# A change to a kernel

A Trainium2 kernel in raw Bass. Each change is traced through the code before it is run; then its result is given, and at the end why.

## The inputs

From the reference program:

~~~python
kernel_name = 'mk_rec_standalone_d1_rec_r8_a6b401'
~~~

The reference program's inputs, by name, type and shape:

~~~text
r_input_ids: int32 [512, 64]
L0_rec_item_emb: float32 [25001, 64]
L0_rec_pos_emb: float32 [64, 64]
L0_rec_ln1_g: float32 [2, 64]
L0_rec_ln1_b: float32 [2, 64]
L0_rec_Wq: float32 [2, 64, 64]
L0_rec_bq: float32 [2, 64]
L0_rec_Wk: float32 [2, 64, 64]
L0_rec_bk: float32 [2, 64]
L0_rec_Wv: float32 [2, 64, 64]
L0_rec_bv: float32 [2, 64]
L0_rec_ln2_g: float32 [2, 64]
L0_rec_ln2_b: float32 [2, 64]
L0_rec_W1: float32 [2, 64, 64]
L0_rec_b1: float32 [2, 64]
L0_rec_W2: float32 [2, 64, 64]
L0_rec_b2: float32 [2, 64]
L0_rec_lnf_g: float32 [64]
L0_rec_lnf_b: float32 [64]
L0_rec_out_item_emb: float32 [25000, 64]
~~~

## The kernel

This version passes the check below. Parts that the changes do not touch are left out, as marked.

~~~python
from contextlib import ExitStack
import concourse.bass as bass
from concourse import mybir
F32 = mybir.dt.float32
BF16 = mybir.dt.bfloat16
I32 = mybir.dt.int32
ALU = mybir.AluOpType
ACT = mybir.ActivationFunctionType
AX = mybir.AxisListType
P = 128
D = 64
EPS = 0.001
NEG = -2.0 ** 32
KEY_OFF = -2.0 ** 100
U = 4
J = 4
W = J * P
T = 2 * J
RSQRT_MAGIC = float(0x5F3759DF)
(VAR, VAR2, VARL, RSTD, RSTD2, RSTDL, TMP, TMP2, TMPL,
 SUM, DIF, MEAN, NMAX, ESUM, INV, XSUM, QMASK, SQ, KSUM, NST) = range(20)
ROWS = 32
# ... lines 23 to 25 left out
def build(nc, ids_tok, ids_last, item_emb, vecs, weights, pos, bv_row, ln_rows, items_t,
          ident_c, center_c, mean_c, causal_c, diag2_c, sel1_c, sel2_c, out):
    n_tiles = ids_tok.shape[1]
    STEPS = n_tiles // (U * T)
    NITEMS = items_t.shape[1]
    B = out.shape[0]
    NROW = item_emb.shape[0]
    QL = B // 2
    LC = U * J * 2
    with ExitStack() as ctx:
        def sb(name, shape, dt=F32):
            return ctx.enter_context(nc.sbuf_tensor(name, shape, dt))
        def sem(name):
            return ctx.enter_context(nc.semaphore(name))
        banks = [ctx.enter_context(nc.psum_tensor(f"bank{i}", [P, 512], F32)) for i in range(8)]
        lo, hi = banks[:4], banks[4:]
        front = banks[:4]
        spare = banks[7]
        def back(stage, u):
            if stage == 0:
                return banks[4 + u]
            return banks[4 + ((stage - 1) * U + u) % 3]
        ident = sb("ident", [P, P])
        center = sb("center", [P, P])
        mean_m = sb("mean_m", [P, P])
        causal = sb("causal", [P, D])
        diag2 = sb("diag2", [P, W])
        sel1 = sb("sel1", [U * T, U * J * P], BF16)
        sel2 = sb("sel2", [U * T, J * P], BF16)
        vec = sb("vec", [P, NVEC])
        vec8 = sb("vec8", [P, 2])
        wbd = sb("wbd", [P, NW, P])
        wmean = sb("wmean", [P, 5])
        pos2 = sb("pos2", [P, D])
        bvr = sb("bvr", [P, D])
        gain_row = sb("gain_row", [P, D])
        bias_row = sb("bias_row", [P, D])
        bv3 = sb("bv3", [P, 3, D], BF16)
        bv_rows = sb("bv_rows", [P, W], BF16)
        ones3 = sb("ones3", [3, P], BF16)
        bkrep = sb("bkrep", [P, W])
        ids_i = sb("ids_i", [P, n_tiles], I32)
        ids_f = sb("ids_f", [P, n_tiles])
        ids_n = sb("ids_n", [P, n_tiles])
        idx = sb("idx", [P, n_tiles], I32)
        idx_now = sb("idx_now", [P, U * T], I32)
        mask = sb("mask", [P, n_tiles])
        idl_i = sb("idl_i", [P, QL], I32)
        mlast = sb("mlast", [P, QL])
        emb = sb("emb", [P, U, W])
        placed_emb = sb("placed_emb", [P, U, W])
        seq = sb("seq", [P, U, W])
        seqT = sb("seqT", [P, U, W])
        KT = sb("KT", [P, U, W])
        V = sb("V", [P, U, W])
        xn = sb("xn", [P, U, W])
        xT = sb("xT", [P, U, W])
        QT = sb("QT", [P, U, W])
        att = sb("att", [P, U, W])
        PT = sb("PT", [P, U, W])
        zq = sb("zq", [P, U, W])
        xg = sb("xg", [P, U, W])
        sel1f = zq[0:U * T, :, :].rearrange("p u w -> p (u w)")
        sel2f = xg[0:U * T, 0, :]
        x2T = sb("x2T", [P, U, W])
        HT = sb("HT", [P, U, W])
        seq2T = sb("seq2T", [P, U, W])
        seq2 = sb("seq2", [P, U, W])
        stat = sb("stat", [P, U, T, 6])
        st = sb("st", [P, NST, U, T])
        koff = sb("koff", [P, U * T])
        koffT = sb("koffT", [U * T, P], BF16)
        koff2 = sb("koff2", [P, U * T])
        koffT2 = sb("koffT2", [U * T, P], BF16)
        xl = sb("xl", [P, 8, LC])
        QB = sb("QB", [P, U, ROWS])
        AB = sb("AB", [P, U, ROWS])
        s2 = sb("s2", [P, W])
        s2v = sb("s2v", [P, 4])
        PT2 = sb("PT2", [P, W])
        o2 = sb("o2", [P, P])
        XL = sb("XL", [P, QL])
        OT = sb("OT", [P, QL])
        s_const = sem("s_const")
        s_ids = sem("s_ids")
        s_zero = sem("s_zero")
        s_prep = sem("s_prep")
        s_idx = sem("s_idx")
        s_now = sem("s_now")
        s_gath = [sem(f"s_gath{u}") for u in range(U)]
        s_room = sem("s_room")
        s_raw = sem("s_raw")
        s_seq = sem("s_seq")
        s_stat = sem("s_stat")
        s_rsq = sem("s_rsq")
        s_var = sem("s_var")
        s_dif = sem("s_dif")
        s_sum = sem("s_sum")
        s_m2 = sem("s_m2")
        s_mean = sem("s_mean")
        s_shift = sem("s_shift")
        s_koff = sem("s_koff")
        s_xn = sem("s_xn")
        s_xg = sem("s_xg")
        s_xsum = sem("s_xsum")
        s_qm = sem("s_qm")
        p_seqT = sem("p_seqT")
        s_seqT = sem("s_seqT")
        p_K = sem("p_K")
        s_K = sem("s_K")
        p_V = sem("p_V")
        s_V = sem("s_V")
        p_koff = sem("p_koff")
        s_koffT = sem("s_koffT")
        p_xT = sem("p_xT")
        s_xT = sem("s_xT")
        p_Q = sem("p_Q")
        s_Q = sem("s_Q")
        p_S = sem("p_S")
        s_S = sem("s_S")
        s_max = sem("s_max")
        s_exp = sem("s_exp")
        s_rec = sem("s_rec")
        s_inv = sem("s_inv")
        s_P = sem("s_P")
        p_PT = sem("p_PT")
        s_PT = sem("s_PT")
        p_z = sem("p_z")
        s_sq = sem("s_sq")
        s_ss = sem("s_ss")
        s_var2 = sem("s_var2")
        s_zn = sem("s_zn")
        p_x2T = sem("p_x2T")
        s_x2T = sem("s_x2T")
        p_H = sem("p_H")
        s_H = sem("s_H")
        p_Y = sem("p_Y")
        s_seq2T = sem("s_seq2T")
        p_seq2 = sem("p_seq2")
        s_seq2 = sem("s_seq2")
        s_ksum2 = sem("s_ksum2")
        s_koff2 = sem("s_koff2")
        c_last = sem("c_last")
        c_pc = sem("c_pc")
        c_cen = sem("c_cen")
        c_sq = sem("c_sq")
        c_pv = sem("c_pv")
        c_var = sem("c_var")
        c_xn = sem("c_xn")
        c_x = sem("c_x")
        c_XL = sem("c_XL")
        c_pq = sem("c_pq")
        c_QB = sem("c_QB")
        c_pa = sem("c_pa")
        c_AB = sem("c_AB")
        c_pk = sem("c_pk")
        c_kT = sem("c_kT")
        c_pS = sem("c_pS")
        c_S = sem("c_S")
        c_max = sem("c_max")
        c_inv = sem("c_inv")
        c_exp = sem("c_exp")
        c_P = sem("c_P")
        c_pPT = sem("c_pPT")
        c_PT = sem("c_PT")
        c_pO = sem("c_pO")
        c_O = sem("c_O")
        c_pOT = sem("c_pOT")
        c_OT = sem("c_OT")
        za = seq[:, 0, 0:QL]
        zc = seq[:, 1, 0:QL]
        zs = seq[:, 2, 0:QL]
        zv = seq[:, 3, 0:QL]
        zr = xn[:, 0, 0:QL]
        zn = xn[:, 1, 0:QL]
        zx = xn[:, 2, 0:QL]
        zh = xn[:, 3, 0:QL]
        zy = att[:, 0, 0:QL]
        zt = x2T[:, 0, 0:QL]
        qml = att[:, 1, 0:QL]
        FT = att[:, 2, :]
        FR = att[:, 3, :]
        FM = PT[:, 0, :]
        f_hi = sb("f_hi", [P, B], BF16)
        f_mid = sb("f_mid", [P, B], BF16)
        f_hl = sb("f_hl", [P, B], BF16)
        NB = 500
        NC = 1000
        CH = NITEMS // NC
        NT = B // P
        it32 = [emb[0:D, 2 * i:2 * i + 2, :].rearrange("p a b -> p (a b)")[:, 0:NC] for i in range(2)]
        irem = xg[0:D, 0:2, :].rearrange("p a b -> p (a b)")[:, 0:NC]
        imid = sb("imid", [D, NC], BF16)
        SLOTS = 4
        ix = [sb(f"ix{i}", [P, NC], BF16) for i in range(SLOTS)]
        iy = [sb(f"iy{i}", [P, NC], BF16) for i in range(SLOTS)]
        AHEAD = 3
        FIRST = 2
        ROUNDS = (CH - FIRST - AHEAD) // SLOTS
        assert CH * NC == NITEMS and FIRST + AHEAD + ROUNDS * SLOTS == CH and CH % 2 == 1
        ost = [(KT, V, QT, HT)[i][:, 2 * k:2 * k + 2, :].rearrange("p a b -> p (a b)")[:, 0:NC]
               for k in range(2) for i in range(4)]
        e_go = sem("e_go")
        e_pe = sem("e_pe")
        e_dve = sem("e_dve")
        e_act = sem("e_act")
        e_var = sem("e_var")
        f_split = sem("f_split")
        i_load = [sem(f"i_load{i}") for i in range(2)]
        i_hi = sem("i_hi")
        i_rem = sem("i_rem")
        i_mid = sem("i_mid")
        i_hs = sem("i_hs")
        i_xy = sem("i_xy")
        i_mm = sem("i_mm")
        o_even = sem("o_even")
        o_odd = sem("o_odd")
        o_st = [sem(f"o_st{i}") for i in range(2)]
        block = ctx.enter_context(nc.Block())
        def v1(c, h=None):
            return vec[:, c:c + 1] if h is None else vec[D * h:D * h + D, c:c + 1]
        def tiles(buf, u):
            return buf[:, u, :].rearrange("p (t f) -> p t f", f=D)
        def spread(small):
            return small.unsqueeze(2).broadcast_to([P, T, D])
        n_const = [0]
        n_prep = [0]
        @block.sync
        def _(sp):
            def load(dst, src):
                sp.dma_start(dst, src).then_inc(s_const, 16)
                n_const[0] += 16
            sp.dma_start(ids_i[:, :], ids_tok).then_inc(s_ids, 16)
            for h in range(2):
                load(idl_i[D * h:D * h + D, :], ids_last[h:h + 1, :].broadcast_to([D, QL]))
            load(ident[:, :], ident_c)
            load(center[:, :], center_c)
            load(mean_m[:, :], mean_c)
            load(causal[:, :], causal_c)
            load(diag2[:, :], diag2_c)
            load(sel1f, sel1_c)
            load(sel2f, sel2_c)
            for h in range(2):
                load(vec[D * h:D * h + D, :], vecs)
                load(pos2[D * h:D * h + D, :], pos)
            load(bvr[:, :], bv_row.broadcast_to([P, D]))
            load(gain_row[:, :], ln_rows[0:1, :].broadcast_to([P, D]))
            load(bias_row[:, :], ln_rows[1:2, :].broadcast_to([P, D]))
            sp.wait_ge(s_zero, 1)
            for h in range(2):
                load(wbd[D * h:D * h + D, :, D * h:D * h + D], weights)
            def store(c, k):
                for t in range(NT):
                    sp.wait_ge(o_even, (c * NT + t) + 1)
                    sp.wait_ge(o_odd, (c * NT + t) + 1)
                    sp.dma_start(out[P * t:P * t + P, bass.ds(c * NC, NC)],
                                 ost[k * NT + t]).then_inc(o_st[k], 16)
            with sp.Fori(0, CH // 2) as c2:
                store(c2 * 2, 0)
                store(c2 * 2 + 1, 1)
            store(CH - 1, 0)
            for k in range(2):
                sp.wait_ge(o_st[k], 16 * NT * ((CH + 1 - k) // 2))
        @block.gpsimd
        def _(pool):
            pool.memset(wbd[:, :, :], 0.0).then_inc(s_zero, 1)
            pool.memset(QB[:, :, :], 0.0).then_inc(s_zero, 1)
            def gather(i, u):
                if u == 0:
                    if not isinstance(i, int) or i > 0:
                        for v in range(U):
                            pool.wait_ge(s_gath[v], i * (16 * T))
                    pool.tensor_copy(idx_now[:, :], idx[:, bass.ds(i * (U * T), U * T)]).then_inc(s_now, 1)
                    pool.wait_ge(s_now, i + 1)
                if not isinstance(i, int) or i > 0:
                    pool.wait_ge(s_raw, (i - 1) * U + u + 1)
                pool.sem_inc(s_room, 1)
                for t in range(T):
                    pool.indirect_dma_start(
                        out=emb[:, u, D * t:D * t + D], out_offset=None, in_=item_emb,
                        in_offset=bass.IndirectOffsetOnAxis(ap=idx_now[:, u * T + t:u * T + t + 1], axis=0),
                    ).then_inc(s_gath[u], 16)
            pool.wait_ge(s_idx, 1)
            pool.wait_ge(s_zero, 2)
            gain_b = gain_row[:, :].unsqueeze(1).broadcast_to([P, T, D])
            def gained(i):
                for u in range(U):
                    if not isinstance(i, int) or i > 0:
                        pool.wait_ge(s_xsum, (i - 1) * U + u + 1)
                    pool.wait_ge(s_xn, i * U + u + 1)
                    pool.tensor_tensor(tiles(xg, u), tiles(xn, u), gain_b, ALU.mult).then_inc(s_xg, 1)
            pos_b = pos2[:, :].unsqueeze(1).broadcast_to([P, T, D])
            def placed(i, u):
                if not isinstance(i, int) or i > 0:
                    pool.wait_ge(s_seq, (i - 1) * U + u + 1)
                pool.wait_ge(s_gath[u], (i + 1) * (16 * T))
                pool.tensor_tensor(tiles(placed_emb, u), tiles(emb, u), pos_b, ALU.add).then_inc(s_raw, 1)
            gather(0, 0)
            gather(0, 1)
            pool.wait_ge(s_const, n_const[0])
            placed(0, 0)
            gather(0, 2)
            placed(0, 1)
            gather(0, 3)
            placed(0, 2)
            placed(0, 3)
            gather(1, 0)
            gather(1, 1)
            gained(0)
            gather(1, 2)
            gather(1, 3)
            for u in range(U):
                placed(1, u)
            gather(2, 0)
            gather(2, 1)
            placed(2, 0)
            gained(1)
            gather(2, 2)
            placed(2, 1)
            gather(2, 3)
            placed(2, 2)
            placed(2, 3)
            for u in range(U):
                gather(3, u)
            for u in range(U):
                placed(3, u)
            gained(2)
            with pool.Fori(4, STEPS) as i:
                for u in range(U):
                    gather(i, u)
                for u in range(U):
                    placed(i, u)
                gained(i - 1)
            gained(STEPS - 1)
            def load_items(c, k, first=False):
                if not first:
                    pool.wait_ge(i_hi, c - 1)
                    pool.wait_ge(i_rem, c - 1)
                pool.dma_start(it32[k], items_t[:, bass.ds(c * NC, NC)]).then_inc(i_load[k], 16)
            pool.wait_ge(s_raw, STEPS * U)
            load_items(0, 0, True)
            load_items(1, 1, True)
            with pool.Fori(1, CH // 2) as c2:
                load_items(c2 * 2, 0)
                load_items(c2 * 2 + 1, 1)
            load_items(CH - 1, 0)
        @block.vector
        def _(dve):
            step_no = n_prep
            def prep(ins):
                step_no[0] += 1
                ins.then_inc(s_prep, 1)
                dve.wait_ge(s_prep, step_no[0])
            dve.wait_ge(s_ids, 16)
            prep(dve.tensor_copy(ids_f[:, :], ids_i[:, :]))
            prep(dve.tensor_scalar(mask[:, :], ids_f[:, :], float(NROW - 1), None, ALU.not_equal))
            prep(dve.tensor_scalar(ids_n[:, :], ids_f[:, :], 0.0, float(NROW), ALU.is_lt, ALU.mult))
            prep(dve.tensor_tensor(ids_f[:, :], ids_f[:, :], ids_n[:, :], ALU.add))
            prep(dve.tensor_scalar(ids_f[:, :], ids_f[:, :], 0.0, float(NROW - 1), ALU.max, ALU.min))
            dve.tensor_copy(idx[:, :], ids_f[:, :]).then_inc(s_idx, 1)
            dve.wait_ge(s_const, n_const[0])
            prep(dve.tensor_scalar(mlast[:, :], idl_i[:, :], float(NROW - 1), None, ALU.not_equal))
            prep(dve.tensor_copy(sel1[:, :], sel1f))
            prep(dve.tensor_copy(sel2[:, :], sel2f))
            prep(dve.tensor_scalar(vec8[:, 0:1], v1(BQ0), 0.125, None, ALU.mult))
            prep(dve.tensor_scalar(vec8[:, 1:2], v1(BQ1), 0.125, None, ALU.mult))
            for h in range(2):
                a, b = D * h, D * h + D
                blk = wbd[a:b, WV0, a:b]
                prep(dve.tensor_reduce(wmean[a:b, 0:1], blk, AX.X, ALU.add))
                prep(dve.tensor_scalar(wmean[a:b, 1:2], wmean[a:b, 0:1], 1.0 / D, None, ALU.mult))
                prep(dve.tensor_scalar(blk, blk, wmean[a:b, 1:2], None, ALU.subtract))
            prep(dve.tensor_reduce(wmean[:, 4:5], bias_row[:, :], AX.X, ALU.add))
            prep(dve.tensor_reduce(wmean[:, 2:3], bvr[:, :], AX.X, ALU.add))
            prep(dve.tensor_scalar(wmean[:, 3:4], wmean[:, 2:3], 1.0 / D, None, ALU.mult))
            prep(dve.tensor_scalar(bvr[:, :], bvr[:, :], wmean[:, 3:4], None, ALU.subtract))
            prep(dve.tensor_copy(bv3[:, 0, :], bvr[:, :]))
            prep(dve.tensor_tensor(bvr[:, :], bvr[:, :], bv3[:, 0, :], ALU.subtract))
            prep(dve.tensor_copy(bv3[:, 1, :], bvr[:, :]))
            prep(dve.tensor_tensor(bvr[:, :], bvr[:, :], bv3[:, 1, :], ALU.subtract))
            prep(dve.tensor_copy(bv3[:, 2, :], bvr[:, :]))
            rows = bv_rows[:, :].rearrange("p (t f) -> p t f", f=D)
            part = [bv3[:, k, :].unsqueeze(1).broadcast_to([P, T, D]) for k in range(3)]
            prep(dve.tensor_scalar(rows, part[0], ident[:, 0:1], None, ALU.mult))
            for k in (1, 2):
                prep(dve.scalar_tensor_tensor(out=rows, in0=part[k], scalar=ident[:, k:k + 1], in1=rows,
                                              op0=ALU.mult, op1=ALU.add))
            prep(dve.memset(ones3[:, :], 1.0))
            prep(dve.memset(bkrep[:, :], 0.0))
            prep(dve.tensor_scalar(bkrep[:, :], bkrep[:, :], v1(BK1), None, ALU.add))
            causal_b = causal[:, :].unsqueeze(1).broadcast_to([P, T, D])
            RSQRT = 11
            def rsqrt_chain(n, rows):
                k = [0]
                def step(ins):
                    k[0] += 1
                    ins.then_inc(s_rsq, 1)
                    dve.wait_ge(s_rsq, n * RSQRT + k[0])
                def rows_of(first):
                    return st[:, first + rows[0]:first + rows[1], :, :].rearrange("p k u t -> p (k u t)")
                v, y, t = rows_of(VAR), rows_of(RSTD), rows_of(TMP)
                step(dve.tensor_scalar(y.bitcast(I32), v.bitcast(I32), 1, None, ALU.logical_shift_right))
                step(dve.tensor_scalar(y.bitcast(I32), y.bitcast(I32), -1.0, RSQRT_MAGIC, ALU.mult, ALU.add))
                for _ in range(3):
                    step(dve.tensor_tensor(t, v, y, ALU.mult))
                    step(dve.scalar_tensor_tensor(out=t, in0=t, scalar=-0.5, in1=y, op0=ALU.mult, op1=ALU.mult))
                    step(dve.scalar_tensor_tensor(out=y, in0=t, scalar=1.5, in1=y, op0=ALU.add, op1=ALU.mult))
            def uses(i):
                return (0, 2, 3, 5)[i] if isinstance(i, int) and i < 4 else i + 3
            def flat(k):
                return st[:, k, :, :].rearrange("p u t -> p (u t)")
            def pre_seq(i):
                for u in range(U):
                    n = i * U + u
                    m = mask[:, bass.ds(n * T, T)]
                    if not isinstance(i, int) or i > 0:
                        dve.wait_ge(p_seqT, (i - 1) * U + u + 1)
                    dve.wait_ge(s_raw, n + 1)
                    dve.tensor_tensor(tiles(seq, u), tiles(placed_emb, u), spread(m), ALU.mult).then_inc(s_seq, 1)
            def pre_bn(i, u):
                dve.wait_ge(s_seq, i * U + u + 1)
                for t in range(T):
                    last = dve.bn_stats(stat[:, u, t, :], seq[:, u, D * t:D * t + D])
                last.then_inc(s_stat, 1)
            def pre_var(i):
                dve.wait_ge(s_stat, i * U + U)
                me, Me = stat[:, :, :, 1], stat[:, :, :, 2]
                mo, Mo = stat[:, :, :, 4], stat[:, :, :, 5]
                dve.tensor_tensor(st[:, DIF, :, :], me, mo, ALU.subtract).then_inc(s_dif, 1)
                dve.tensor_tensor(st[:, SUM, :, :], me, mo, ALU.add).then_inc(s_sum, 1)
                dve.wait_ge(s_dif, 2 * i + 1)
                dve.tensor_tensor(flat(DIF), flat(DIF), flat(DIF), ALU.mult).then_inc(s_dif, 1)
                dve.tensor_tensor(st[:, TMP, :, :], Me, Mo, ALU.add).then_inc(s_m2, 1)
                dve.wait_ge(s_sum, i + 1)
                dve.tensor_scalar(flat(MEAN), flat(SUM), 0.5, None, ALU.mult).then_inc(s_mean, 1)
                dve.wait_ge(s_dif, 2 * i + 2)
                dve.wait_ge(s_m2, 2 * i + 1)
                dve.scalar_tensor_tensor(out=flat(TMP), in0=flat(DIF), scalar=D / 4.0, in1=flat(TMP),
                                         op0=ALU.mult, op1=ALU.add).then_inc(s_m2, 1)
                dve.wait_ge(s_m2, 2 * i + 2)
                dve.tensor_scalar(flat(VAR), flat(TMP), 1.0 / D, EPS, ALU.mult, ALU.add).then_inc(s_var, 1)
                dve.wait_ge(s_var, i + 1)
            def pre_norm(i):
                dve.wait_ge(s_mean, i + 1)
                for u in range(U):
                    n = i * U + u
                    if not isinstance(i, int) or i > 0:
                        dve.wait_ge(p_xT, (i - 1) * U + u + 1)
                        dve.wait_ge(s_xg, (i - 1) * U + u + 1)
                    dve.tensor_tensor(tiles(xn, u), tiles(seq, u), spread(st[:, MEAN, u, :]),
                                      ALU.subtract).then_inc(s_shift, 1)
                    dve.wait_ge(s_shift, n + 1)
                    dve.tensor_tensor(tiles(xn, u), tiles(xn, u), spread(st[:, RSTD, u, :]),
                                      ALU.mult).then_inc(s_xn, 1)
                dve.tensor_scalar(koff[:, :], flat(SUM), 0.0, KEY_OFF, ALU.is_equal, ALU.mult).then_inc(s_koff, 1)
            def front_qmask(i):
                for u in range(U):
                    dve.wait_ge(s_xg, i * U + u + 1)
                    dve.tensor_reduce(st[:, XSUM, u, :], tiles(xg, u), AX.X, ALU.add).then_inc(s_xsum, 1)
                dve.wait_ge(s_xsum, i * U + U)
                nat = st[:, XSUM, :, :].rearrange("p u (j h) -> p (u j) h", h=2)
                scl = st[:, QMASK, :, :].rearrange("p u (j s) -> p (u j) s", s=2)
                for h in range(2):
                    for s in range(2):
                        last = dve.tensor_scalar(scl[D * h:D * h + D, :, s], nat[D * s:D * s + D, :, h],
                                                 wmean[D * s:D * s + D, 4:5], 0.0, ALU.add, ALU.not_equal)
                last.then_inc(s_qm, 1)
            def front_scores(i, u):
                n = i * U + u
                dve.wait_ge(p_S, n + 1)
                if not isinstance(i, int) or i > 0:
                    dve.wait_ge(p_PT, (i - 1) * U + u + 1)
                sc = front[u][:, :].rearrange("p (t k) -> p t k", k=D)
                dve.scalar_tensor_tensor(out=tiles(att, u), in0=sc, scalar=NEG, in1=causal_b,
                                         op0=ALU.max, op1=ALU.min).then_inc(s_S, 1)
                dve.wait_ge(s_S, n + 1)
                dve.tensor_reduce(st[:, NMAX, u, :], tiles(att, u), AX.X, ALU.max,
                                  negate=True).then_inc(s_max, 1)
            def front_norm(i, u):
                n = i * U + u
                dve.wait_ge(s_exp, n + 1)
                dve.reciprocal(st[:, INV, u, :], st[:, ESUM, u, :]).then_inc(s_rec, 1)
                dve.wait_ge(s_rec, n + 1)
                dve.wait_ge(s_qm, i + 1)
                dve.tensor_tensor(st[:, INV, u, :], st[:, INV, u, :], st[:, QMASK, u, :],
                                  ALU.mult).then_inc(s_inv, 1)
                dve.wait_ge(s_inv, n + 1)
                dve.tensor_tensor(tiles(att, u), tiles(att, u), spread(st[:, INV, u, :]),
                                  ALU.mult).then_inc(s_P, 1)
            def back_square_sum(i, u):
                dve.wait_ge(s_sq, i * U + u + 1)
                dve.tensor_reduce(st[:, SQ, u, :], tiles(zq, u), AX.X, ALU.add).then_inc(s_ss, 1)
            def back_var(i):
                dve.wait_ge(s_ss, i * U + U)
                dve.tensor_scalar(flat(VAR2), flat(SQ), 1.0 / D, EPS, ALU.mult, ALU.add).then_inc(s_var2, 1)
                dve.wait_ge(s_var2, i + 1)
            def back_norm(i):
                for u in range(U):
                    z = back(0, u)[:, :].rearrange("p (t f) -> p t f", f=D)
                    dve.tensor_tensor(tiles(zq, u), z, spread(st[:, RSTD2, u, :]), ALU.mult).then_inc(s_zn, 1)
            def back_out(i, u):
                if not isinstance(i, int) or i > 0:
                    dve.wait_ge(c_pS, i)
                dve.wait_ge(p_Y, i * U + u + 1)
                dve.scalar_tensor_tensor(out=seq2T[:, u, :], in0=back(3, u)[:, :], scalar=v1(B20),
                                         in1=x2T[:, u, :], op0=ALU.add, op1=ALU.add).then_inc(s_seq2T, 1)
            def last_columns(i):
                dve.wait_ge(s_seq2T, i * U + U)
                cols = seq2T[:, :, :].rearrange("p u (c q) -> p u c q", q=D)[:, :, :, D - 1]
                dve.tensor_tensor(xl[:, 0, :].rearrange("p (u c) -> p u c", u=U), cols,
                                  mlast[:, bass.ds(i * LC, LC)].rearrange("p (u c) -> p u c", u=U),
                                  ALU.mult).then_inc(c_last, 1)
            def back_tokens(i, groups):
                for u in groups:
                    n = i * U + u
                    if not isinstance(i, int) or i > 0:
                        dve.wait_ge(c_pO, i)
                    dve.wait_ge(p_seq2, n + 1)
                    m = mask[:, bass.ds(n * T, T)]
                    dve.tensor_tensor(tiles(seq2, u), back(4, u)[:, :].rearrange("p (t f) -> p t f", f=D),
                                      spread(m), ALU.mult).then_inc(s_seq2, 1)
            def back_key_mask(i):
                for u in range(U):
                    dve.wait_ge(s_seq2, i * U + u + 1)
                    last = dve.tensor_reduce(st[:, KSUM, u, :], tiles(seq2, u), AX.X, ALU.add)
                last.then_inc(s_ksum2, 1)
                dve.wait_ge(s_ksum2, i + 1)
                dve.tensor_scalar(koff2[:, :], flat(KSUM), 0.0, KEY_OFF,
                                  ALU.is_equal, ALU.mult).then_inc(s_koff2, 1)
            def last_centre(i):
                dve.wait_ge(c_pc, i + 1)
                dve.tensor_copy(xl[:, 1, :], spare[:, 0:LC]).then_inc(c_cen, 1)
                dve.wait_ge(c_cen, i + 1)
                dve.tensor_tensor(xl[:, 2, :], xl[:, 1, :], xl[:, 1, :], ALU.mult).then_inc(c_sq, 1)
            def last_var(i):
                dve.wait_ge(c_pv, i + 1)
                dve.tensor_scalar(flat(VARL), spare[:, 0:LC], EPS, None, ALU.add).then_inc(c_var, 1)
                dve.wait_ge(c_var, i + 1)
            def last_norm(i):
                dve.tensor_tensor(xl[:, 5, :], xl[:, 1, :], flat(RSTDL), ALU.mult).then_inc(c_xn, 1)
            def last_scores(i):
                dve.wait_ge(c_pS, i + 1)
                dve.scalar_tensor_tensor(out=s2[:, :], in0=spare[:, :], scalar=NEG, in1=diag2[:, :],
                                         op0=ALU.max, op1=ALU.min).then_inc(c_S, 1)
                dve.wait_ge(c_S, i + 1)
                dve.tensor_reduce(s2v[:, 0:1], s2[:, :], AX.X, ALU.max, negate=True).then_inc(c_max, 1)
            def last_probs(i):
                dve.wait_ge(c_exp, i + 1)
                dve.reciprocal(s2v[:, 2:3], s2v[:, 1:2]).then_inc(c_inv, 1)
                dve.wait_ge(c_inv, i + 1)
                dve.tensor_scalar(s2[:, :], s2[:, :], s2v[:, 2:3], None, ALU.mult).then_inc(c_P, 1)
            def last_attended(i):
                dve.wait_ge(c_pO, i + 1)
                dve.tensor_copy(o2[:, :], spare[:, 0:P]).then_inc(c_O, 1)
            def last_store(i):
                dve.wait_ge(c_pOT, i + 1)
                src = spare[:, 0:P].rearrange("p (u m) -> p u m", u=U)
                for h in range(2):
                    a, b = D * h, D * h + D
                    last = dve.tensor_copy(OT[a:b, bass.ds(i * LC, LC)].rearrange("p (u c) -> p u c", u=U),
                                           src[a:b, :, 2 * J * h:2 * J * h + 2 * J])
                last.then_inc(c_OT, 1)
            def pre(i):
                pre_seq(i)
                for u in range(U):
                    pre_bn(i, u)
                pre_var(i)
                rsqrt_chain((0, 1, None, 4, 6)[i], (0, 1))
                pre_norm(i)
            def split(c, slot):
                dve.wait_ge(i_hi, c + 1)
                if not isinstance(c, int) or c > 0:
                    dve.wait_ge(i_xy, c)
                dve.tensor_tensor(irem, it32[0 if slot % 2 == 0 else 1], ix[slot][0:D, :],
                                  ALU.subtract).then_inc(i_rem, 1)
                dve.wait_ge(i_rem, c + 1)
                dve.tensor_copy(imid[:, :], irem).then_inc(i_mid, 1)
                dve.wait_ge(i_mid, c + 1)
                dve.tensor_copy(ix[slot][D:P, :], imid[:, :])
                dve.tensor_tensor(iy[slot][0:D, :], irem, imid[:, :], ALU.subtract).then_inc(i_xy, 1)
            EARLY, MIDDLE, LATE, ROWS_LATE = 1, 2, 3, 4
            def body(i, when, a, b, c):
                p = when == EARLY
                own = isinstance(i, int) and i == 2
                if c:
                    back_key_mask(i - 2)
# ... lines 612 to 627 left out
                if p or b or c:
                    rsqrt_chain(uses(i), (0 if p or own else 1 if b else 2, 3 if c else 2 if b else 1))
                if c:
                    last_norm(i - 2)
                if c and not b:
                    split(0, 0)
                    split(1, 1)
# ... lines 635 to 646 left out
                for u in range(U):
                    if a:
                        front_scores(i, u)
                    if u == 0 and c:
                        last_probs(i - 2)
                    if b:
                        back_out(i - 1, u)
                    if u >= 2 and a:
                        front_norm(i, u - 2)
                if b:
# ... lines 657 to 681 left out
            body(3, MIDDLE, True, True, True)
            with dve.Fori(4, STEPS - 1) as i:
                body(i, EARLY, True, True, True)
            body(STEPS - 1, False, True, True, True)
            body(STEPS, False, False, True, True)
            def drain_even(c, k, free=None):
                if free is not None:
                    dve.wait_ge(o_st[k], free)
                for t in range(NT):
                    dve.wait_ge(i_mm, c * NT * 2 + 2 * t + 1)
                    dve.tensor_copy(ost[k * NT + t][:, 0:NB], banks[2 * t][:, 0:NB]).then_inc(o_even, 1)
            body(STEPS + 1, False, False, False, True)
            def own(ins, k=[0]):
                k[0] += 1
                ins.then_inc(e_dve, 1)
                dve.wait_ge(e_dve, k[0])
            def rsqrt():
                own(dve.reciprocal(zr, zr))
                own(dve.tensor_tensor(zt, zv, zr, ALU.mult))
                own(dve.tensor_tensor(zt, zt, zr, ALU.mult))
                own(dve.tensor_scalar(zt, zt, -0.5, 1.5, ALU.mult, ALU.add))
                own(dve.tensor_tensor(zr, zr, zt, ALU.mult))
            dve.wait_ge(c_OT, STEPS)
            dve.drain().then_inc(e_go, 1)
            dve.wait_ge(e_pe, 2)
            own(dve.tensor_scalar(qml, hi[1][:, 0:QL], 0.0, None, ALU.not_equal))
            own(dve.scalar_tensor_tensor(out=za, in0=hi[0][:, 0:QL], scalar=v1(BV1), in1=qml,
                                         op0=ALU.add, op1=ALU.mult))
            own(dve.tensor_tensor(za, za, XL[:, :], ALU.add))
            dve.wait_ge(e_pe, 3)
            own(dve.tensor_copy(zc, lo[0][:, 0:QL]))
            dve.wait_ge(e_pe, 4)
            dve.tensor_scalar(zv, lo[1][:, 0:QL], EPS, None, ALU.add).then_inc(e_var, 1)
            dve.wait_ge(e_act, 2)
            rsqrt()
# ... lines 717 to 719 left out
            own(dve.scalar_tensor_tensor(out=zy, in0=lo[3][:, 0:QL], scalar=v1(B21), in1=zx,
                                         op0=ALU.add, op1=ALU.add))
            own(dve.tensor_tensor(zy, zy, mlast[:, :], ALU.mult))
            dve.wait_ge(e_pe, 7)
            own(dve.tensor_copy(zc, hi[2][:, 0:QL]))
            dve.wait_ge(e_pe, 8)
            dve.tensor_scalar(zv, hi[3][:, 0:QL], EPS, None, ALU.add).then_inc(e_var, 1)
            dve.wait_ge(e_act, 6)
            rsqrt()
# ... lines 729 to 741 left out
            for c in range(FIRST):
                split(c + AHEAD, (c + AHEAD) % SLOTS)
                drain_even(c, c)
            with dve.Fori(0, ROUNDS) as rd:
                for q in range(SLOTS):
                    c = rd * SLOTS + (FIRST + q)
# ... lines 748 to 752 left out
        def _(act):
            def front_copy(i, out, p_sem, s_sem, func=ACT.Copy, **kw):
                for u in range(U):
                    act.wait_ge(p_sem, i * U + u + 1)
                    act.activation(out[:, u, :], front[u][:, :], func, **kw).then_inc(s_sem, 1)
            def front_values(i):
                for u in range(U):
                    if not isinstance(i, int) or i > 0:
                        act.wait_ge(p_z, (i - 1) * U + u + 1)
                    act.wait_ge(p_V, i * U + u + 1)
                    act.activation(V[:, u, :], front[u][:, :], ACT.Copy).then_inc(s_V, 1)
            def front_koffT(i):
                act.wait_ge(p_koff, i + 1)
                act.activation(koffT[:, :], front[0][0:U * T, 0:P], ACT.Copy).then_inc(s_koffT, 1)
            def front_exp(i, groups):
                for u in groups:
                    act.wait_ge(s_max, i * U + u + 1)
                    for t in range(T):
                        blk = att[:, u, D * t:D * t + D]
                        last = act.activation(blk, blk, ACT.Exp, bias=st[:, NMAX, u, t:t + 1],
                                              accum_out=st[:, ESUM, u, t:t + 1])
                    last.then_inc(s_exp, 1)
            def back_copy(i, k, out, p_sem, s_sem, func, groups=range(U), **kw):
                for u in groups:
                    act.wait_ge(p_sem, i * U + u + 1)
                    act.activation(out[:, u, :], back(k, u)[:, :], func, **kw).then_inc(s_sem, 1)
            def last_keys(i):
                act.wait_ge(c_pk, i + 1)
                act.activation(koffT2[:, :], spare[0:U * T, 0:P], ACT.Copy).then_inc(c_kT, 1)
            def last_affine(i):
                act.wait_ge(c_xn, i + 1)
                act.activation(xl[:, 7, :], xl[:, 5, :], ACT.Identity, bias=v1(LN1B1),
                               scale=v1(LN1G1)).then_inc(c_x, 1)
            def last_keep(i):
                act.activation(XL[:, bass.ds(i * LC, LC)], xl[:, 5, :], ACT.Identity, bias=v1(LN1B1),
                               scale=v1(LN1G1)).then_inc(c_XL, 1)
            def last_query(i):
                act.wait_ge(c_pq, i + 1)
                for h in range(2):
                    a, b = D * h, D * h + D
                    last = act.activation(QB[a:b, :, 2 * J * h:2 * J * h + 2 * J],
                                          spare[a:b, 0:LC].rearrange("p (u c) -> p u c", u=U), ACT.Identity,
                                          bias=vec8[a:b, 1:2], scale=0.125)
                last.then_inc(c_QB, 1)
            def last_weighted(i):
                act.wait_ge(c_pa, i + 1)
                act.activation(AB[:, :, :].rearrange("p u c -> p (u c)"), spare[:, 0:P],
                               ACT.Copy).then_inc(c_AB, 1)
            def last_exp(i):
                act.wait_ge(c_max, i + 1)
                act.activation(s2[:, :], s2[:, :], ACT.Exp, bias=s2v[:, 0:1],
                               accum_out=s2v[:, 1:2]).then_inc(c_exp, 1)
            def last_turned(i):
                act.wait_ge(c_pPT, i + 1)
                act.activation(PT2[:, :], spare[:, :], ACT.Copy).then_inc(c_PT, 1)
# ... lines 808 to 843 left out
            body(1, True, True, False)
            with act.Fori(2, STEPS) as i:
                body(i, True, True, True)
            body(STEPS, False, True, True)
            def high(c, slot, loads):
                act.wait_ge(i_load[slot % 2], loads * 16)
                if not isinstance(c, int) or c >= SLOTS:
                    act.wait_ge(i_mm, (c - (SLOTS - 1)) * (2 * NT))
                act.activation(ix[slot][0:D, :], it32[slot % 2], ACT.Copy).then_inc(i_hi, 1)
                act.wait_ge(i_hi, c + 1)
                act.activation(iy[slot][D:P, :], ix[slot][0:D, :], ACT.Copy).then_inc(i_hs, 1)
            def drain_odd(c, k, free=None):
                if free is not None:
                    act.wait_ge(o_st[k], free)
                for t in range(NT):
                    act.wait_ge(i_mm, c * NT * 2 + 2 * t + 2)
                    act.activation(ost[k * NT + t][:, NB:NC], banks[2 * t + 1][:, 0:NB],
                                   ACT.Copy).then_inc(o_odd, 1)
            high(0, 0, 1)
            high(1, 1, 1)
            body(STEPS + 1, False, False, True)
            act.wait_ge(e_dve, 4)
            act.activation(zs, lo[0][:, 0:QL], ACT.Square).then_inc(e_act, 1)
# ... lines 867 to 878 left out
            for c in range(2, FIRST + AHEAD):
                high(c, c % SLOTS, c // 2 + 1)
                if c >= AHEAD:
                    drain_odd(c - AHEAD, c - AHEAD)
            with act.Fori(0, ROUNDS) as rd:
                for q in range(SLOTS):
                    c = rd * SLOTS + (FIRST + q)
# ... lines 886 to 890 left out
        def _(pe):
            def mm(o, l, r, start=True):
                return pe.matmul(o, l, r, start=start, stop=True, skip_group_check=True)
            def turn(bank, src):
                for j in range(J):
                    last = pe.transpose(bank[:, P * j:P * j + P], src[:, P * j:P * j + P], ident[:, :])
                return last
            pe.wait_ge(s_prep, n_prep[0])
            pe.wait_ge(s_const, n_const[0])
            def front_seqT(i):
                for u in range(U):
                    n = i * U + u
                    if not isinstance(i, int) or i > 0:
                        pe.wait_ge(s_PT, (i - 1) * U + u + 1)
                    pe.wait_ge(s_seq, n + 1)
                    turn(front[u], seq[:, u, :]).then_inc(p_seqT, 1)
            def front_keys(i):
                for u in range(U):
                    pe.wait_ge(s_seqT, i * U + u + 1)
                    mm(front[u][:, :], wbd[:, WK0, :], seqT[:, u, :]).then_inc(p_K, 1)
            def front_values(i):
                for u in range(U):
                    pe.wait_ge(s_K, i * U + u + 1)
                    mm(front[u][:, :], ones3[:, :], bv_rows[0:3, :])
                    for j in range(J):
                        last = mm(front[u][:, P * j:P * j + P], seqT[:, u, P * j:P * j + P], wbd[:, WV0, :], False)
                    last.then_inc(p_V, 1)
            def front_koffT(i):
                pe.wait_ge(s_V, i * U + 1)
                pe.wait_ge(s_koff, i + 1)
                pe.transpose(front[0][0:U * T, 0:P], koff[:, :], ident[:, :]).then_inc(p_koff, 1)
            def front_xT(i, groups):
                pe.wait_ge(s_koffT, i + 1)
                for u in groups:
                    n = i * U + u
                    pe.wait_ge(s_V, n + 1)
                    pe.wait_ge(s_xn, n + 1)
                    turn(front[u], xn[:, u, :]).then_inc(p_xT, 1)
            def front_query(i):
                for u in range(U):
                    pe.wait_ge(s_xT, i * U + u + 1)
                    mm(front[u][:, :], wbd[:, WQ0, :], xT[:, u, :]).then_inc(p_Q, 1)
            def front_scores(i, u):
                pe.wait_ge(s_Q, i * U + u + 1)
                for j in range(J):
                    mm(front[u][:, P * j:P * j + P], sel1[:, (u * J + j) * P:(u * J + j) * P + P],
                       koffT[:, :], j == 0)
                for h in range(2):
                    a, b = D * h, D * h + D
                    for c in range(T):
                        last = mm(front[u][a:b, D * c:D * c + D], QT[a:b, u, D * c:D * c + D],
                                  KT[a:b, u, D * c:D * c + D], False)
                last.then_inc(p_S, 1)
            def front_turn(i, groups):
                for u in groups:
                    pe.wait_ge(s_P, i * U + u + 1)
                    turn(front[u], att[:, u, :]).then_inc(p_PT, 1)
            def back_room(i, u, before, same):
                if u < U - 1:
                    pe.wait_ge(before, i * U + u + 2)
                else:
                    pe.wait_ge(same, i * U + 1)
            def back_hidden(i):
                for u in range(U):
                    back_room(i, u, s_x2T, s_H)
                    pe.wait_ge(s_x2T, i * U + u + 1)
                    mm(back(2, u)[:, :], wbd[:, W10, :], x2T[:, u, :]).then_inc(p_H, 1)
            def back_out(i, u):
                back_room(i, u, s_H, s_seq2T)
                pe.wait_ge(s_H, i * U + u + 1)
                mm(back(3, u)[:, :], wbd[:, W20, :], HT[:, u, :]).then_inc(p_Y, 1)
            def last_weighted(i):
                pe.wait_ge(c_QB, i + 1)
                mm(spare[:, 0:P], wbd[:, WKT1, :], QB[:, :, :].rearrange("p u c -> p (u c)")).then_inc(c_pa, 1)
            def last_scores(i):
                pe.wait_ge(c_kT, i + 1)
                for j in range(J):
                    mm(spare[:, P * j:P * j + P], sel2[:, P * j:P * j + P], koffT2[:, :], j == 0)
                mm(spare[:, :], QB[:, :, :].rearrange("p u c -> p (u c)"), bkrep[:, :], False)
                for u in range(U):
                    last = mm(spare[ROWS * u:ROWS * u + ROWS, :], AB[:, u, :], seq2T[:, u, :], False)
                last.then_inc(c_pS, 1)
            def last_turn(i):
                pe.wait_ge(c_P, i + 1)
                turn(spare, s2[:, :]).then_inc(c_pPT, 1)
            def last_attend(i):
                pe.wait_ge(c_PT, i + 1)
                for u in range(U):
                    for j in range(J):
                        last = mm(spare[ROWS * u:ROWS * u + ROWS, 0:P],
                                  PT2[:, P * j + ROWS * u:P * j + ROWS * u + ROWS],
                                  seq2[:, u, P * j:P * j + P], j == 0)
                last.then_inc(c_pO, 1)
            def last_back(i):
                pe.wait_ge(c_O, i + 1)
                pe.transpose(spare[:, 0:P], o2[:, :], ident[:, :]).then_inc(c_pOT, 1)
            def back_z(i):
                for u in range(U):
                    if not isinstance(i, int) or i > 0:
                        if u < U - 1:
                            pe.wait_ge(s_seq2, i * U)
                        else:
                            pe.wait_ge(c_var, i)
                    pe.wait_ge(s_PT, i * U + u + 1)
# ... lines 995 to 1002 left out
            def back_x2T(i, groups):
                for u in groups:
                    if u == U - 1:
                        pe.wait_ge(s_x2T, i * U + 1)
                    pe.wait_ge(s_zn, i * U + u + 1)
                    turn(back(1, u), zq[:, u, :]).then_inc(p_x2T, 1)
            def back_tokens(i, groups):
                for u in groups:
                    back_room(i, u, s_seq2T, s_seq2)
                    pe.wait_ge(s_seq2T, i * U + u + 1)
                    turn(back(4, u), seq2T[:, u, :]).then_inc(p_seq2, 1)
            def last_centre(i):
                if not isinstance(i, int) or i > 0:
                    pe.wait_ge(c_OT, i)
                pe.wait_ge(c_last, i + 1)
                mm(spare[:, 0:LC], center[:, :], xl[:, 0, :]).then_inc(c_pc, 1)
            def last_var(i):
                pe.wait_ge(c_sq, i + 1)
                mm(spare[:, 0:LC], mean_m[:, :], xl[:, 2, :]).then_inc(c_pv, 1)
            def last_query(i, b):
                if b:
                    pe.wait_ge(s_zn, (i + 2) * U)
                pe.wait_ge(c_x, i + 1)
                mm(spare[:, 0:LC], wbd[:, WQ1, :], xl[:, 7, :]).then_inc(c_pq, 1)
            def last_keys(i):
                pe.wait_ge(c_AB, i + 1)
                pe.wait_ge(s_koff2, i + 1)
                pe.transpose(spare[0:U * T, 0:P], koff2[:, :], ident[:, :]).then_inc(c_pk, 1)
# ... lines 1031 to 1086 left out
            body(1, True, True, False)
            with pe.Fori(2, STEPS) as i:
                body(i, True, True, True)
            body(STEPS, False, True, True)
            body(STEPS + 1, False, False, True)
            pe.wait_ge(c_OT, STEPS)
            mm(hi[0][:, 0:QL], wbd[:, WV1, :], OT[:, :]).then_inc(e_pe, 1)
            mm(hi[1][:, 0:QL], mean_m[:, :], XL[:, :]).then_inc(e_pe, 1)
# ... lines 1095 to 1107 left out
            def product(c, slot):
                pe.wait_ge(i_xy, c + 1)
                pe.wait_ge(i_hs, c + 1)
                for t in range(NT):
                    for half in range(2):
                        b = banks[2 * t + half]
                        if not isinstance(c, int) or c > 0:
                            pe.wait_ge(o_even if half == 0 else o_odd, (c - 1) * NT + t + 1)
                        xs = ix[slot][:, NB * half:NB * half + NB]
                        ys = iy[slot][:, NB * half:NB * half + NB]
# ... lines 1118 to 1121 left out
            product(0, 0)
            with pe.Fori(0, CH // SLOTS) as rd:
                for q in range(SLOTS):
                    product(rd * SLOTS + (1 + q), (1 + q) % SLOTS)
def kernel(r_input_ids, L0_rec_item_emb, L0_rec_pos_emb, L0_rec_ln1_g, L0_rec_ln1_b, L0_rec_Wq, L0_rec_bq,
           L0_rec_Wk, L0_rec_bk, L0_rec_Wv, L0_rec_bv, L0_rec_ln2_g, L0_rec_ln2_b, L0_rec_W1, L0_rec_b1,
           L0_rec_W2, L0_rec_b2, L0_rec_lnf_g, L0_rec_lnf_b, L0_rec_out_item_emb):
    import numpy as np
    import concourse.bacc as bacc
    from concourse.bass_utils import run_bass_kernel_spmd
    a = lambda x: np.ascontiguousarray(x)
# ... lines 1133 to 1181 left out
    args = [nc.dram_tensor(k, v.shape, mybir.dt.from_np(v.dtype), kind="ExternalInput").ap()
            for k, v in arrays.items()]
    out = nc.dram_tensor("scores_out", (nb, L0_rec_out_item_emb.shape[0]), F32, kind="ExternalOutput").ap()
# ... lines 1185 to 1188 left out
~~~

## The check

Each version is built for the chip and then run in the instruction-level simulator with its race detector on. The run must end, and the outputs must be finite and agree with the reference within bounds. A version can fail by a data race, a semaphore race, a deadlock, NaN or inf, wrong values, a read of memory that it has not written, or a refusal by the build. The simulator fills memory that was never written with NaN and refuses most reads of bytes that still belong to an earlier tile. The race detector takes semaphore waits and drains, with what follows from them, as order. Queue order serves between TensorE's matmuls and transposes, except in the row-tile case below; on another engine it does not order a compute instruction's write after an earlier compute instruction's read, whatever the distance. It also counts as data races, when nothing orders them, two engines on one PSUM bank and 32-partition quadrant, reads included; two matmuls from different row tiles of one tiling mode into one bank and quadrant; and two Pool instructions in which different Q7 cores both read or both write the same 16 partitions, the cores being counted from each operand's start partition. A wait on an engine's compute instruction covers its earlier compute instructions. Most reads of SBUF or PSUM bytes last written under another tensor's name are refused, padding included.

## Change 1, to the kernel above

~~~diff
--- before.py
+++ after.py
@@ -248,6 +248,9 @@
             return buf[:, u, :].rearrange("p (t f) -> p t f", f=D)
         def spread(small):
             return small.unsqueeze(2).broadcast_to([P, T, D])
+        gain_b = gain_row[:, :].unsqueeze(1).broadcast_to([P, T, D])
+        pos_b = pos2[:, :].unsqueeze(1).broadcast_to([P, T, D])
+        DVE_STEPS = 2
         n_const = [0]
         n_prep = [0]
         @block.sync
@@ -307,50 +310,39 @@
                     ).then_inc(s_gath[u], 16)
             pool.wait_ge(s_idx, 1)
             pool.wait_ge(s_zero, 2)
-            gain_b = gain_row[:, :].unsqueeze(1).broadcast_to([P, T, D])
             def gained(i):
                 for u in range(U):
                     if not isinstance(i, int) or i > 0:
                         pool.wait_ge(s_xsum, (i - 1) * U + u + 1)
                     pool.wait_ge(s_xn, i * U + u + 1)
                     pool.tensor_tensor(tiles(xg, u), tiles(xn, u), gain_b, ALU.mult).then_inc(s_xg, 1)
-            pos_b = pos2[:, :].unsqueeze(1).broadcast_to([P, T, D])
             def placed(i, u):
                 if not isinstance(i, int) or i > 0:
                     pool.wait_ge(s_seq, (i - 1) * U + u + 1)
                 pool.wait_ge(s_gath[u], (i + 1) * (16 * T))
                 pool.tensor_tensor(tiles(placed_emb, u), tiles(emb, u), pos_b, ALU.add).then_inc(s_raw, 1)
-            gather(0, 0)
-            gather(0, 1)
+            for i in range(DVE_STEPS):
+                for u in range(U):
+                    gather(i, u)
             pool.wait_ge(s_const, n_const[0])
-            placed(0, 0)
-            gather(0, 2)
-            placed(0, 1)
-            gather(0, 3)
-            placed(0, 2)
-            placed(0, 3)
-            gather(1, 0)
-            gather(1, 1)
-            gained(0)
-            gather(1, 2)
-            gather(1, 3)
             for u in range(U):
-                placed(1, u)
-            gather(2, 0)
-            gather(2, 1)
-            placed(2, 0)
-            gained(1)
-            gather(2, 2)
-            placed(2, 1)
-            gather(2, 3)
-            placed(2, 2)
-            placed(2, 3)
+                gather(2, u)
+                if u:
+                    placed(2, u - 1)
+            placed(2, U - 1)
             for u in range(U):
                 gather(3, u)
             for u in range(U):
                 placed(3, u)
+            gather(4, 0)
+            gather(4, 1)
             gained(2)
-            with pool.Fori(4, STEPS) as i:
+            gather(4, 2)
+            gather(4, 3)
+            for u in range(U):
+                placed(4, u)
+            gained(3)
+            with pool.Fori(5, STEPS) as i:
                 for u in range(U):
                     gather(i, u)
                 for u in range(U):
@@ -440,6 +432,9 @@
                     m = mask[:, bass.ds(n * T, T)]
                     if not isinstance(i, int) or i > 0:
                         dve.wait_ge(p_seqT, (i - 1) * U + u + 1)
+                    if isinstance(i, int) and i < DVE_STEPS:
+                        dve.wait_ge(s_gath[u], (i + 1) * (16 * T))
+                        dve.tensor_tensor(tiles(placed_emb, u), tiles(emb, u), pos_b, ALU.add).then_inc(s_raw, 1)
                     dve.wait_ge(s_raw, n + 1)
                     dve.tensor_tensor(tiles(seq, u), tiles(placed_emb, u), spread(m), ALU.mult).then_inc(s_seq, 1)
             def pre_bn(i, u):
@@ -480,6 +475,9 @@
                 dve.tensor_scalar(koff[:, :], flat(SUM), 0.0, KEY_OFF, ALU.is_equal, ALU.mult).then_inc(s_koff, 1)
             def front_qmask(i):
                 for u in range(U):
+                    if isinstance(i, int) and i < DVE_STEPS:
+                        dve.wait_ge(s_xn, i * U + u + 1)
+                        dve.tensor_tensor(tiles(xg, u), tiles(xn, u), gain_b, ALU.mult).then_inc(s_xg, 1)
                     dve.wait_ge(s_xg, i * U + u + 1)
                     dve.tensor_reduce(st[:, XSUM, u, :], tiles(xg, u), AX.X, ALU.add).then_inc(s_xsum, 1)
                 dve.wait_ge(s_xsum, i * U + U)
~~~

### Trace

1. Hunks in diff order.
 - Shared helpers: `gain_b` and `pos_b` become block-level views of `gain_row` and `pos2`; `DVE_STEPS = 2` is new.
 - Pool: `placed(0..1)` and `gained(0..1)` go. Steps 0 and 1 are only gathered, step 2 is gathered with `placed` one group behind, and the `Fori` starts at 5 with step 4 written out. Touches `emb`, `placed_emb`, `xg`, `idx_now`, `s_raw`, `s_xg`, `s_gath`.
 - `pre_seq`: for i of 0 and 1, Vector waits on `s_gath[u]` and does the position add, incrementing `s_raw`.
 - `front_qmask`: for i of 0 and 1, Vector does the gain multiply into `xg`, incrementing `s_xg`.

2. Operands of the new Vector instructions. `emb`, `placed_emb`, `xn`, `xg`, `pos2` and `gain_row` are all F32 SBUF tensors starting at partition 0, and the broadcast views are the ones Pool used before. Both SBUF inputs start in quadrant 0, so the Trainium skill's VectorE hang condition on inputs in different quadrants does not arise. `pos2` and `gain_row` come from Sync loads; Vector has executed `dve.wait_ge(s_const, n_const[0])` during its preparation. Legal and initialised.

3. Do `sel1f` and `sel2f` still get read before their homes are overwritten? `sel2f` lives in `xg[0:32, 0, :]`. `prep(dve.tensor_copy(sel2[:, :], sel2f))` is followed by a wait on its own `s_prep` increment, and the first Vector write to `xg` comes much later on the same queue. That wait closes it.

4. Write after read on `placed_emb` within Vector. The n = 4 add overwrites group 0, which the n = 0 multiply read. `pre_bn(0, 0)` has `dve.wait_ge(s_seq, 1)`, met by that multiply, before `pre_seq(1)`. Ordered. For `xg`, the n = 4 multiply follows the n = 0 reduce; `dve.wait_ge(s_xsum, i * U + U)` in `front_qmask(0)` covers it. Read after write inside each new pair goes through `s_raw` and `s_xg`.

5. Start of Pool. `gather(0, u)` needs nothing from `s_raw`. `gather(1, 0)` waits for all four `s_gath[v]` at 128, rewrites `idx_now`, then waits `s_raw >= 1`. Vector's `pre_seq(0)` waits `s_gath[0] >= 128`, adds and increments, with no demand on Pool beyond the gathers. `gather(1, 3)` needs 4. Only Vector increments so far, in order 1 to 4, so each count names one add, and the overwrite of `emb` is after its read.

6. Step 2 on Pool, by hand:
 - `gather(2, 0)`: `s_gath[v] >= 256` for every v, then `s_raw >= (2 - 1) * 4 + 0 + 1 = 5`.
 - `gather(2, 1)`: `s_raw >= 6`.
 - `placed(2, 0)`: `s_seq >= 5`, `s_gath[0] >= 384`, then an add with `.then_inc(s_raw, 1)`.
 - `gather(2, 2)`: `s_raw >= 7`.
 - `placed(2, 1)`: `s_seq >= 6`, then another increment.
 - `gather(2, 3)`: `s_raw >= 8`.

 Vector in `pre_seq(1)` for u = 2 waits `p_seqT >= 3` and `s_gath[2] >= 256`, adds, increments, and waits `s_raw >= 7`. For u = 3 it waits `s_raw >= 8`.

7. Can Pool's increment come before Vector's seventh? Pool at `placed(2, 0)` has learned only that Vector completed adds n = 4 and n = 5 and the multiply n = 4. The gather counts at 256 say that step 1's gathers landed, not that Vector consumed groups 2 and 3. Vector's n = 6 add additionally waits on `p_seqT >= 3` from TensorE, which Pool never waits for here. So nothing orders `placed(2, 0)`'s increment after the n = 6 and n = 7 increments. With `s_raw` at 6, Pool may make it 7.

8. What follows from a 7 made by Pool?
 - Vector's own `dve.wait_ge(s_raw, n + 1)` with n = 6 asks for 7 and can be met by Pool's increment while the n = 6 add is still in flight. The multiply then reads `placed_emb` group 2 unordered.
 - `gather(2, 2)` asks for 7 and can be met by Pool's own increment. The gather then overwrites `emb[:, 2]` while Vector's n = 6 add may not have read it.

 One count has two possible producers on two engines. That is a semaphore race, with a data race as its consequence. In the passing version all `s_raw` increments were Pool's, in queue order, so each count had one meaning.

9. Would timing hide it? `gather(2, 0)` is eight indirect DMAs, and the Trainium skill puts roughly 2 µs fixed cost on each DMA, so Vector likely does n = 6 and n = 7 first in simulated time. The check takes waits and drains as order, however, and no wait carries this one. A lucky schedule does not remove the finding.

10. The same question for `s_xg`. Vector makes counts 1 to 8 and Pool's `gained(2)` starts at 9. `gained(2)` at u = 0 waits `s_xsum >= 5` and `s_xn >= 9`. The latter is `pre_norm(2)`, which itself waits `s_xg >= 5`. If `front_qmask(1)` stands before `pre_norm(2)` on Vector's queue, all eight Vector increments precede and this hand-over is ordered. If it stands after, Vector waits for its own later instruction and stops. The deciding lines of `body` are left out, so this stays open and is not counted.

11. The remaining Pool order. `gather(4, 0)` needs `s_raw >= 13`, made by `placed(3, 0)`. `gained(2)` precedes `gather(4, 2)` and needs `s_xn` 9 to 12 and `s_xsum` 5 to 8, which depend on no step-4 gather. `placed(4, u)` needs `s_seq` 13 to 16 from `pre_seq(3)`, whose `s_raw` counts 13 to 16 come from `placed(3, u)`. `gained(3)` follows. At i = 5 the loop does gather, `placed(5)`, `gained(4)`, and the last trip is STEPS - 1, followed by `gained(STEPS - 1)`. Nothing is skipped, and totals stay at STEPS * U, so `pool.wait_ge(s_raw, STEPS * U)` is reachable.

12. Weighing. The hand-over of `s_raw` from Vector to Pool at counts 7 and 8 is visible in printed lines and holds regardless of hidden ones. The `emb` overwrite is its consequence and could be reported instead, and a hang from the hidden order in `body` is possible. The forecast is a semaphore race on `s_raw`, in steps 1 and 2.

Verdict before the run: it fails with a semaphore race (chance of passing: 9 in 100).

### Result

The version failed with a semaphore race.

~~~text
SemaphoreRace: Pool (I-452) increments semaphore 111:s_raw from 8 to 9 and is not ordered after DVE (I-1252)'s wait for it >= 7, which can be met by DVE (I-1250) (incremented it to 7) and also by this update: on hardware the wait may pass after either.
~~~

## Trying a fix

Step 7 found this: I-452 is the increment of `placed(2, 0)`, taking `s_raw` from 8 to 9; I-1250 is Vector's n = 6 add and I-1252 its wait for 7. Pool must learn that all eight Vector hand-overs are finished; `s_seq` at 8 shows it.

~~~diff
--- before.py
+++ after.py
@@ -328,4 +328,6 @@
             for u in range(U):
                 gather(2, u)
+                if u == 1:
+                    pool.wait_ge(s_seq, DVE_STEPS * U)
                 if u:
                     placed(2, u - 1)
~~~

`s_seq` reaches 8 with Vector's n = 7 multiply, behind its waits for `s_raw` at 7 and 8, so Pool's first increment can only make 9. Step 1's gathers are already issued, and `pre_seq(1)` needs no step-2 gather, so the new wait should not block. The remaining risk is the left-out order of `front_qmask` and the next `pre_norm`, which could stop Vector on `s_xg`; the chain numbers of `uses` make a workable order likely. Chance of passing: 80 in 100.

The patched version passed the check.

The pass confirms that `s_seq` at 8 closes the race and that the order of `front_qmask` and the next `pre_norm`, which the forecast guessed from left-out lines, does not stop Vector. The patched version was not run on a chip. It cures the fault and keeps the change. It gives up overlap: `placed(2, 0)`, `gather(2, 2)` and `gather(2, 3)` now wait for all of step 1's multiplies.

## Why change 1 failed

The check's rule decides: an increment that a wait did not count but that could also meet it must be ordered after that wait, or after the increments it counted. Before the change Pool's queue order gave this, as Pool alone incremented `s_raw`. On a chip an early Pool increment could let the n = 6 multiply read before its add has landed; the Trainium skill's Vector engine page says a same-engine read after write needs a semaphore. How often is not known.

The trace in hindsight. Step 7 decided it, and step 8 drew the consequence. Step 9 expected Vector to be first in simulated time, and the message's "from 8 to 9" bears that out. Step 10 left `s_xg` open. The patched version settles it: had `pre_norm(2)` stood before `front_qmask(1)`, Vector would have stopped, and the run passed, so the ordered case holds. The `emb` overwrite of step 8 is gone too, since Pool makes no count before its wait for `s_seq` at 8, and `gather(2, 2)` can only be met by Vector's seventh.

To carry over. When some producers of a counting semaphore move to another engine, check, for every wait on the previous engine's last counts, that the next engine's first increment is ordered after that wait or after the increments that the wait counts. One wait on a later result of that engine can supply this; otherwise give each engine its own semaphore and rebase every wait, the final total included.
